# A change to a kernel

A Trainium2 kernel in raw Bass. Each change is traced through the code before it is run; then its result is given, and at the end why.

## The inputs

From the reference program:

~~~python
kernel_name = 'mk_adj_seq_d1_adj_128_027991'
_drawn_inputs = setup_inputs
def setup_inputs(seed: int = 0):
    np.random.seed(seed)
    _w = jnp.asarray
    def _rec_inputs():
        import jax
        import jax.numpy as jnp
        _gk = jax.random.key(seed)
        x = -0.003407 + 1.001 * jax.random.normal(jax.random.fold_in(_gk, 1), (3327, 128), jnp.float32)
        _a = jax.random.bernoulli(jax.random.fold_in(_gk, 2), 0.00120228, (3327, 3327))
        adj = _a.astype(jnp.int32)
        return x, adj
    x, adj = _rec_inputs()
    def _L0_gnn_setup():
        import jax, jax.numpy as jnp
        import numpy as np
        LAYER_IDX = 2
        T = 5
        K = 2
        EXP_DILATION = False
        QUANTILES = (0.25, 0.5, 0.75)
        SELF_RATIO = 0.5
        USE_SELF = True
        RESIDUAL = True
        key = jax.random.key(seed)
        kx, ka, kw = jax.random.split(key, 3)
        N, D = (1024, 128)
        x = jax.random.normal(kx, (N, D), dtype=jnp.float32)
        A = (jax.random.uniform(ka, (N, N)) < 0.05).astype(jnp.int32)
        W = jax.random.normal(kw, (D, D), dtype=jnp.float32) / np.sqrt(D).astype(np.float32)
        b = jnp.zeros((D,), dtype=jnp.float32)
        return {'x': x, 'A': A, 'W': W, 'b': b}
    _L0_gnn_all = _L0_gnn_setup()
    _L0_gnn_in = {k: v for k, v in _L0_gnn_all.items() if k in ('W', 'b', )}
    del _L0_gnn_all
    return {
        "x": x,
        "adj": adj,
        "L0_gnn_W": _L0_gnn_in["W"],
        "L0_gnn_b": _L0_gnn_in["b"],
    }
def setup_inputs(seed=0):
    import zlib
    import numpy as np
    out = dict(_drawn_inputs(seed))
    spreads = {'L0_gnn_b': (0.0, 0.1)}
    factors = {}
    for name, (base, spread) in spreads.items():
        noise = np.random.default_rng([zlib.crc32(name.encode()), seed]).standard_normal(out[name].shape)
        drawn = base * np.exp(spread * noise) if base else spread * noise
        out[name] = jnp.asarray(drawn.astype(out[name].dtype))
    for name, factor in factors.items():
        out[name] = (out[name] * factor).astype(out[name].dtype)
    return out
~~~

## The kernel

This version passes the check below. Parts that the changes do not touch are left out, as marked.

~~~python
from contextlib import ExitStack
import concourse.bass as bass
import numpy as np
from concourse import mybir
F32 = mybir.dt.float32
BF16 = mybir.dt.bfloat16
I32 = mybir.dt.int32
U32 = mybir.dt.uint32
ALU = mybir.AluOpType
ACT = mybir.ActivationFunctionType
AX = mybir.AxisListType
P = 128
GT = 6
RING = 6
BANKS = 3
AHEAD = 1
CHUNK = 3
BITS = 16
TOP = 16
LEVELS = 3
SLOTS = 12
MID = 32
BIG = float(np.finfo(np.float32).max)
NOROW = 8192
THIRD_HALF = float(np.float32(0.5) * np.float32(1.0 / 3.0))
EXPONENT = 0x7F800000
def build(nc, x, adj, W, b, flag_rows, out):
    N, D = x.shape
    assert D == P
    NW = -(-N // BITS)
    assert NW <= 256 and 8 + BITS <= 24
    NP = NW * BITS
    NT = -(-N // P)
    LAST = N - P
    NG = NT // GT
    TT = NT - NG * GT
    assert 0 < TT <= CHUNK and GT % CHUNK == 0 and GT == RING and GT % BANKS == 0 and NG >= 3
    NC = GT // CHUNK
    NF = (LEVELS + 1) * TOP + 3
    SUM = (LEVELS + 1) * TOP
    with ExitStack() as ctx:
        def sb(name, shape, dt):
            return ctx.enter_context(nc.sbuf_tensor(name, shape, dt))
        def psum(name, shape, dt=F32):
            return ctx.enter_context(nc.psum_tensor(name, shape, dt))
        def sem(name):
            return ctx.enter_context(nc.semaphore(name))
# ... lines 48 to 59 left out
        before = sb("before", [P, P], BF16)
# ... lines 61 to 67 left out
        pads = sb("pads", [P, 2, D], F32)
# ... lines 69 to 87 left out
        flags = sb("flags", [P, 3, GT], BF16)
        mid_here = sb("mid_here", [P, 1], F32)
        mid_before = sb("mid_before", [P, 1], BF16)
        place = sb("place", [P, 3, GT], F32)
        hot = sb("hot", [P, 2, GT, P], BF16)
        hot_mid = sb("hot_mid", [P, GT, MID], BF16)
        hotT = sb("hotT", [P, 2, GT * P], F32)
        exponent = sb("exponent", [P, 2, LEVELS * TOP], I32)
        col_base = sb("col_base", [P, 2, TOP], F32)
        cand = sb("cand", [P, 2, LEVELS * TOP], F32)
        cand_rest = sb("cand_rest", [P, LEVELS * TOP], F32)
        top_a = sb("top_a", [P, 8], F32)
        top_b = sb("top_b", [P, TOP], F32)
        gone = sb("gone", [P, 2], F32)
        odd = sb("odd", [P, 1], F32)
        kept = sb("kept", [P, TOP], F32)
        keys = sb("keys", [P, SLOTS], F32)
        keys0 = sb("keys0", [P, SLOTS], F32)
        missing = sb("missing", [P, SLOTS], F32)
        idx = sb("idx", [P, SLOTS], U32)
        idx_tail = sb("idx_tail", [P, SLOTS], U32)
        w_low = sb("w_low", [P, 2, 2], F32)
        ga_all = sb("ga", [P, SLOTS, D], F32)
        ga_tail = sb("ga_tail", [P, SLOTS, D], F32)
        gb = sb("gb", [P, SLOTS, D], F32)
        agg = sb("agg", [P, 2, D], F32)
        combT = sb("combT", [P, CHUNK * P], F32)
        res = sb("res", [P, NC, CHUNK, D], F32)
        mid = sb("mid", [MID, NF], F32)
        mid_exp = sb("mid_exp", [MID, LEVELS * TOP], I32)
# ... lines 118 to 155 left out
        ps_hotT = psum("ps_hotT", [P, 1024], BF16)
        ps_comb = psum("ps_comb", [P, 512])
# ... lines 158 to 173 left out
        s_sq = sem("adj_squared")
# ... lines 175 to 179 left out
        s_comp = sem("blocks_filled")
        s_idx = sem("indices_ready")
        s_pads = sem("pads_written")
        s_go = sem("gathers_issued")
        s_gath = sem("rows_gathered")
        s_gath_tail = sem("tail_rows_gathered")
        s_agg = sem("agg_ready")
        s_hps = sem("hotT_in_psum")
        s_hT = sem("hotT_copied")
        s_cps = sem("comb_in_psum")
        s_comb = sem("comb_copied")
        s_ops = sem("out_in_psum")
        s_res = sem("result_ready")
# ... lines 193 to 218 left out
        def groups(eng, front):
            front(0, GT, 0)
            front(1, GT, 1)
            with eng.Fori(2, NG) as g:
                front(g, GT, 2)
            front(NG, TT, 2)
        @block.sync
        def _(sp):
            def load(g, i, wait):
                if wait:
                    sp.wait_ge(s_sq, g * GT + (i + 1 - RING))
                t = g * GT + i
                src = adj[LAST:N, :] if isinstance(g, int) and t == NT - 1 else adj[bass.ds(t * P, P), :]
                sp.dma_start(adj_ring[i % RING][:, 0:N], src).then_inc(s_adj[i % RING], 16)
            def front(g, tiles, older):
                for i in range(tiles):
                    load(g, i, wait=older > 0)
                    if older == 0 and i == 0:
                        sp.dma_start(w_in[:], W).then_inc(s_wb, 16)
                        sp.dma_start(b_row[:], b.rearrange("(a d) -> a d", a=1)).then_inc(s_wb, 16)
                        sp.dma_start(b_col[:], b.rearrange("(d a) -> d a", a=1)).then_inc(s_wb, 16)
            groups(sp, front)
            sp.wait_ge(s_sln, 1)
            n_slow = sp.value_load(slow_n[0:1, 0:1], min_val=0, max_val=N)
            with sp.If(n_slow > 0):
                sp.dma_start(flag_rows[0:(NT - 1) * P].rearrange("(t p) -> p t", p=P),
                             slow_i[:, 0:NT - 1], allow_slow_non_contiguous=True).then_inc(s_slsc, 16)
                sp.dma_start(flag_rows[(NT - 1) * P:N].rearrange("(p a) -> p a", a=1),
                             slow_i[NT * P - N:P, NT - 1:NT], allow_slow_non_contiguous=True).then_inc(s_slsc, 16)
                sp.wait_ge(s_mwr, 16)
                sp.wait_ge(s_slsc, 32)
                sp.dma_start(slow_row, flag_rows.rearrange("(a n) -> a n", a=1)).then_inc(s_slin, 16)
                sp.dma_start(xT, x.rearrange("n d -> d n"), allow_slow_non_contiguous=True).then_inc(s_slin, 16)
                sp.wait_ge(s_slin, 32)
                with sp.Fori(0, N) as r:
                    is_slow = sp.value_load(slow_row[0:1, bass.ds(r, 1)], min_val=0, max_val=1)
                    with sp.If(is_slow > 0):
                        sp.dma_start(a_row[:, 0:N], adj[bass.ds(r, 1), :].broadcast_to([P, N])).then_inc(s_ra, 16)
                        sp.wait_ge(s_ro, 1)
                        sp.sem_clear(s_ro)
                        sp.dma_start(out[bass.ds(r, 1), :].rearrange("a d -> d a"), out_col[:],
                                     allow_slow_non_contiguous=True).then_inc(s_rw, 16)
                        sp.wait_ge(s_rw, 16)
                        sp.sem_clear(s_rw)
        @block.gpsimd
        def _(pool):
            steps = [0]
            def step(ins):
                steps[0] += 1
                ins.then_inc(s_pool_step, 1)
                pool.wait_ge(s_pool_step, steps[0])
            step(nc.gpsimd.memset(ident[:], 0.0))
            step(nc.gpsimd.affine_select(out=ident[:], in_=ident[:], compare_op=ALU.not_equal, fill=1.0, base=0,
# ... lines 272 to 275 left out
            step(nc.gpsimd.iota(word_no[:], [[1, NW]], base=0, channel_multiplier=0,
                                allow_small_or_imprecise_dtypes=True))
            nc.gpsimd.memset(ones_f[:], 1.0).then_inc(s_const, 1)
            step(nc.gpsimd.iota(dest_no[:], [[1, P]], base=1, channel_multiplier=0,
                                allow_small_or_imprecise_dtypes=True))
# ... lines 281 to 286 left out
            step(nc.gpsimd.iota(row_code[:, :, 1], [[0, NT]], base=0, channel_multiplier=1,
                                allow_small_or_imprecise_dtypes=True))
            step(nc.gpsimd.iota(row_code[:, NT - 1:NT, 1], [[0, 1]], base=LAST % 64, channel_multiplier=1,
                                allow_small_or_imprecise_dtypes=True))
            step(nc.gpsimd.memset(counts_here[:], 1.0))
            step(nc.gpsimd.memset(counts_here[0:NT * P - N, NT - 1:NT], 0.0))
            step(nc.gpsimd.memset(pads[:, 0, :], -BIG))
            step(nc.gpsimd.memset(pads[:, 1, :], BIG))
            step(nc.gpsimd.memset(ga_all[:], 0.0))
            step(nc.gpsimd.memset(ga_tail[:], 0.0))
            step(nc.gpsimd.memset(gb[:], 0.0))
            step(nc.gpsimd.memset(mid_x[:], 0.0))
            step(nc.gpsimd.iota(spread[:], [[16, 2], [1, 16], [0, 8]], base=0, channel_multiplier=-1,
                                allow_small_or_imprecise_dtypes=True))
            nc.gpsimd.iota(part_i[:], [[0, 1]], base=0, channel_multiplier=1).then_inc(s_const, 1)
            def load_x(g):
                pool.dma_start(x_grp[:], x[bass.ds(g * (GT * P), GT * P), :].rearrange("(t p) d -> p t d", p=P)
                               ).then_inc(s_x, 16)
            def back(g, tiles):
                for c in range(-(-tiles // CHUNK)):
                    pool.wait_ge(s_res, g * NC + (c + 1))
                    pool.sem_inc(s_go, 1)
                    n = min(CHUNK, tiles - c * CHUNK)
                    if tiles == GT:
                        rows = out[bass.ds(g * (GT * P) + c * CHUNK * P, n * P), :]
                        pool.dma_start(rows.rearrange("(t p) d -> p t d", p=P), res[:, c, 0:n, :]).then_inc(s_wr, 16)
                    else:
                        first = (NG * GT) * P
                        pool.dma_start(out[first:LAST + 1, :].rearrange("(t p) d -> p t d", p=P),
                                       res[:, 0, 0:TT - 1, :]).then_inc(s_wr, 16)
                        pool.dma_start(out[LAST + 1:LAST + 113, :], res[1:113, 0, TT - 1, :]).then_inc(s_wr, 16)
                        pool.dma_start(out[LAST + 113:N, :], res[113:P, 0, TT - 1, :]).then_inc(s_wr, 16)
            def front(g, tiles, older):
                if older == 2:
                    back(g - 2, GT)
                    load_x(g - 1)
                tail = tiles < GT
                if not tail and older:
                    pool.wait_ge(s_agg, g)
                    pool.sem_inc(s_go, 1)
                nc.gpsimd.tensor_copy((ga_tail if tail else ga_all)[:, SLOTS - 2:SLOTS, :], pads[:]).then_inc(s_pads, 1)
                pool.wait_ge(s_idx, g + 1)
                pool.wait_ge(s_pads, g + 1)
                pool.sem_inc(s_go, 1)
                for s in range(SLOTS):
                    nc.gpsimd.indirect_dma_start(
                        (ga_tail if tail else ga_all)[:, s, :], None, x,
                        bass.IndirectOffsetOnAxis(ap=(idx_tail if tail else idx)[:, s:s + 1], axis=0),
                        bounds_check=N - 1, oob_is_err=False).then_inc(s_gath_tail if tail else s_gath, 16)
            load_x(0)
            pool.dma_start(x_tail[:, 0:TT - 1, :],
                           x[NG * GT * P:(NT - 1) * P, :].rearrange("(t p) d -> p t d", p=P)).then_inc(s_x_tail, 16)
            pool.dma_start(x_tail[:, TT - 1, :], x[LAST:N, :]).then_inc(s_x_tail, 16)
            groups(pool, front)
            pool.wait_ge(s_midx, 1)
            nc.gpsimd.indirect_dma_start(mid_x[:], None, x, bass.IndirectOffsetOnAxis(ap=mid_row[:], axis=0),
                                         bounds_check=N - 1, oob_is_err=False).then_inc(s_mgath, 16)
            pool.wait_ge(s_midx, 2)
            pool.wait_ge(s_mpads, 1)
            for u in range(4):
                nc.gpsimd.indirect_dma_start(mid_g[:, u, :], None, x,
                                             bass.IndirectOffsetOnAxis(ap=mid_idx[:, u:u + 1], axis=0),
                                             bounds_check=N - 1, oob_is_err=False).then_inc(s_mgath, 16)
            back(NG - 1, GT)
            back(NG, TT)
            pool.wait_ge(s_mres, 1)
            pool.wait_ge(s_wr, 16 * (NG * NC + 3))
            nc.gpsimd.indirect_dma_start(out, bass.IndirectOffsetOnAxis(ap=mid_row[:], axis=0), mid_out[:], None,
                                         bounds_check=N - 1, oob_is_err=False).then_inc(s_mwr, 16)
            pool.wait_ge(s_mwr, 16)
        @block.scalar
        def _(act):
            def square(g, i, wait):
                act.wait_ge(s_adj[i % RING], g * 16 + 16)
                if wait:
                    act.wait_ge(s_words, g * GT + (i + 1 - RING))
                else:
                    act.wait_ge(s_vconst, 1)
                nc.scalar.activation(sq_ring[:, i % RING, :], adj_ring[i % RING][:], ACT.Square,
                                     accum_out=row_sum[:, bass.ds(g * GT + i, 1)]).then_inc(s_sq, 1)
            def hot_copy(g, tiles, k):
                act.wait_ge(s_hps, g * 2 + (k + 1))
                if not isinstance(g, int) or g >= 1:
                    act.wait_ge(s_cps, g * NC)
                nc.scalar.activation(hotT[:, k, 0:tiles * P], ps_hotT[:, 0:tiles * P], ACT.Copy).then_inc(s_hT, 1)
            def comb_copy(g, tiles, c):
                n = min(CHUNK, tiles - c * CHUNK) * P
                act.wait_ge(s_cps, g * NC + (c + 1))
                if not (isinstance(g, int) and g == 0 and c == 0):
                    act.wait_ge(s_ops, g * NC + c)
                nc.scalar.activation(combT[:, 0:n], ps_comb[:, 0:n], ACT.Copy).then_inc(s_comb, 1)
            def result_copy(g, tiles, c):
                n = min(CHUNK, tiles - c * CHUNK)
                act.wait_ge(s_ops, g * NC + (c + 1))
                if not isinstance(g, int) or g > 0:
                    act.wait_ge(s_wr, g * (NC * 16))
                nc.scalar.activation(res[:, c, 0:n, :], ps_out[c][:, 0:n * P].rearrange("p (t d) -> p t d", d=D),
                                     ACT.Copy).then_inc(s_res, 1)
            def front(g, tiles, older):
                for i in range(0 if older == 0 else TT, tiles):
                    square(g, i, wait=older > 0)
                    if older == 0 and i == 0:
                        act.wait_ge(s_wps, 1)
                        nc.scalar.activation(wT[:], ps_comb[:, 0:D], ACT.Copy).then_inc(s_wT, 1)
                if tiles == GT:
                    square(g + 1, 0, wait=True)
                if older == 2:
                    comb_copy(g - 2, GT, 0)
                if tiles == GT:
                    for i in range(1, TT):
                        square(g + 1, i, wait=True)
                if older == 2:
                    result_copy(g - 2, GT, 0)
                    comb_copy(g - 2, GT, 1)
                if older:
                    hot_copy(g - 1, GT, 0)
                if older == 2:
                    result_copy(g - 2, GT, 1)
                if older:
                    hot_copy(g - 1, GT, 1)
            groups(act, front)
            for u in range(4):
                last = nc.scalar.activation(mid_g[:, u, :], mid_pads[:], ACT.Copy)
            last.then_inc(s_mpads, 1)
            comb_copy(NG - 1, GT, 0)
            result_copy(NG - 1, GT, 0)
            comb_copy(NG - 1, GT, 1)
            hot_copy(NG, TT, 0)
            result_copy(NG - 1, GT, 1)
            hot_copy(NG, TT, 1)
            comb_copy(NG, TT, 0)
            result_copy(NG, TT, 0)
            act.wait_ge(s_mT, 1)
            for u in range(4):
                h, sh = u // 2, u % 2
                last = nc.scalar.activation(mid_s[:, 0, sh * 8:sh * 8 + 8, h * 16:h * 16 + 16],
# ... lines 423 to 425 left out
        def _(pe):
            pe.wait_ge(s_const, 1)
            pe.wait_ge(s_wb, 48)
            nc.tensor.transpose(ps_comb[:, 0:D], w_in[:], ident[:]).then_inc(s_wps, 1)
            pe.wait_ge(s_vconst, 1)
            def pack(g, i, wait):
                pe.wait_ge(s_sq, g * GT + (i + 1))
                if wait:
                    pe.wait_ge(s_top, g * GT + (i + 1 - BANKS))
                bank = ps_words[i % BANKS][:, 0:NW]
                nc.tensor.matmul(bank, ones_bf[0:1, :], word_no[0:1, :], start=True, stop=False)
                for k in range(BITS):
                    last = nc.tensor.matmul(bank, bit_diag[:, k, :], sq_ring[:, i % RING, k * NW:(k + 1) * NW],
                                            start=False, stop=(k == BITS - 1))
                last.then_inc(s_words, 1)
            def turn_hot(g, tiles, k):
                pe.wait_ge(s_hot, g + 1)
                if not (isinstance(g, int) and g == 0 and k == 0):
                    pe.wait_ge(s_hT, g * 2 + k)
                for i in range(tiles):
                    last = nc.tensor.transpose(ps_hotT[:, i * P:(i + 1) * P], hot[:, k, i, :], ident_bf[:])
                last.then_inc(s_hps, 1)
            def combine(g, tiles, c):
                n = min(CHUNK, tiles - c * CHUNK)
                xs = x_tail if tiles < GT else x_grp
                pe.wait_ge(s_agg, g + 1)
                pe.wait_ge(s_hT, g * 2 + 2)
                if tiles < GT:
                    pe.wait_ge(s_x_tail, 32)
                else:
                    pe.wait_ge(s_x, g * 16 + 16)
                if isinstance(g, int) and g == 0 and c == 0:
                    pe.wait_ge(s_wT, 1)
                else:
                    pe.wait_ge(s_comb, g * NC + c)
                for k in range(2):
                    nc.tensor.matmul(ps_comb[:, 0:n * P], agg[:, k, :], hotT[:, k, c * CHUNK * P:(c * CHUNK + n) * P],
                                     start=(k == 0), stop=False)
                for i in range(n):
                    last = nc.tensor.matmul(ps_comb[:, i * P:(i + 1) * P], xs[:, c * CHUNK + i, :],
                                            half_ident[:], start=False, stop=(i == n - 1))
                last.then_inc(s_cps, 1)
            def project(g, tiles, c):
                n = min(CHUNK, tiles - c * CHUNK)
                xs = x_tail if tiles < GT else x_grp
                if not isinstance(g, int) or g > 0:
                    pe.wait_ge(s_res, g * NC)
                nc.tensor.matmul(ps_out[c][:, 0:n * P], ident[:], xs[:, c * CHUNK:c * CHUNK + n, :].rearrange(
                    "p t d -> p (t d)"), start=True, stop=False)
                pe.wait_ge(s_comb, g * NC + (c + 1))
                for i in range(n):
                    nc.tensor.matmul(ps_out[c][:, i * P:(i + 1) * P], ones_f[0:1, :], b_row[:],
                                     start=False, stop=False)
                    last = nc.tensor.matmul(ps_out[c][:, i * P:(i + 1) * P], combT[:, i * P:(i + 1) * P], wT[:],
                                            start=False, stop=(i == n - 1))
                last.then_inc(s_ops, 1)
            def places(g, tiles):
                pe.wait_ge(s_flags, g + 1)
                nc.tensor.matmul(ps_place[:, :, 0:tiles], before[:], flags[:, :, 0:tiles], start=True, stop=False)
                for d in range(1, tiles):
                    nc.tensor.matmul(ps_place[:, :, d:tiles], ones_bf[:], flags[:, :, 0:tiles - d],
                                     start=False, stop=False)
                for i in range(tiles):
                    last = nc.tensor.matmul(ps_place[:, 2, i:i + 1], ones_bf[:], mid_before[:], start=False,
                                            stop=(i == tiles - 1))
                last.then_inc(s_place, 1)
            def fill_blocks(g, tiles):
                pe.wait_ge(s_hot, g + 1)
                for k in range(2):
                    for i in range(tiles):
                        nc.tensor.matmul(ps_bl[:, k, :], hot[:, k, i, :], high[:, i, 0:SUM + 1],
                                         start=(i == 0), stop=(i == tiles - 1))
                for i in range(tiles):
                    last = nc.tensor.matmul(ps_mid, hot_mid[:, i, :], high[:, i, :], start=(i == 0),
                                            stop=(i == tiles - 1))
                last.then_inc(s_comp, 1)
            def front(g, tiles, older):
                for i in range(0 if older == 0 else AHEAD, tiles):
                    pack(g, i, wait=older > 0 or i >= BANKS)
                places(g, tiles)
                if older == 2:
                    combine(g - 2, GT, 0)
                    project(g - 2, GT, 0)
                if tiles == GT:
                    pack(g + 1, 0, wait=True)
                if older == 2:
                    combine(g - 2, GT, 1)
                if older:
                    turn_hot(g - 1, GT, 0)
                if older == 2:
                    project(g - 2, GT, 1)
                if older:
                    turn_hot(g - 1, GT, 1)
                if tiles == GT:
                    for i in range(1, AHEAD):
                        pack(g + 1, i, wait=True)
                fill_blocks(g, tiles)
            groups(pe, front)
            pe.wait_ge(s_mkeys, 1)
            for h in range(2):
                nc.tensor.matmul(ps_words[0][:, h * TOP:(h + 1) * TOP], spread[:, h, :], mid_top[:],
                                 start=True, stop=True)
            nc.tensor.matmul(ps_words[0][:, 64:64 + MID], ones_f[0:MID, :], mid_ndiag[:], start=True,
                             stop=True).then_inc(s_mspread, 1)
            combine(NG - 1, GT, 0)
            project(NG - 1, GT, 0)
            combine(NG - 1, GT, 1)
            turn_hot(NG, TT, 0)
            project(NG - 1, GT, 1)
            turn_hot(NG, TT, 1)
            combine(NG, TT, 0)
            project(NG, TT, 0)
            pe.wait_ge(s_mgath, 16 * 5)
            pe.wait_ge(s_res, NG * NC)
            for u in range(4):
                last = nc.tensor.transpose(ps_mT[:, u * P:(u + 1) * P], mid_g[:, u, :], ident[:])
            last.then_inc(s_mT, 1)
            nc.tensor.matmul(ps_words[1][:, 0:MID], mid_x[:], half_ident[0:MID, 0:MID], start=True,
                             stop=True).then_inc(s_mxT, 1)
            pe.wait_ge(s_mcomb, 1)
            nc.tensor.matmul(ps_words[2][0:MID, 0:D], mid_t[:, 1, :], wT[:], start=True, stop=False)
            nc.tensor.matmul(ps_words[2][0:MID, 0:D], ones_f[0:1, 0:MID], b_row[:], start=False,
                             stop=True).then_inc(s_mops, 1)
            pe.wait_ge(s_slsum, 1)
            nc.tensor.matmul(ps_small[:, 0:1], ones_f[:], slow_sum[:], start=True, stop=True).then_inc(s_slps, 1)
            pe.wait_ge(s_sln, 1)
            n_slow = pe.value_load(slow_n[0:1, 0:1], min_val=0, max_val=N)
            with pe.If(n_slow > 0):
                pe.wait_ge(s_slin, 32)
                with pe.Fori(0, N) as r:
                    is_slow = pe.value_load(slow_row[0:1, bass.ds(r, 1)], min_val=0, max_val=1)
                    with pe.If(is_slow > 0):
                        pe.wait_ge(s_rc, 1)
                        pe.sem_clear(s_rc)
                        nc.tensor.matmul(ps_out[0][:, 0:1], wT[:], comb_col[:], start=True, stop=True).then_inc(s_rp, 1)
        @block.vector
        def _(dve):
            v = nc.vector
            steps = [0]
            def step(ins):
                steps[0] += 1
                ins.then_inc(s_step, 1)
                dve.wait_ge(s_step, steps[0])
            def restart():
                dve.sem_clear(s_step)
                steps[0] = 0
            def did(ins):
                steps[0] += 1
                ins.then_inc(s_step, 1)
                return steps[0]
            def need(n):
                dve.wait_ge(s_step, n)
            for i in range(RING):
                step(v.memset(adj_ring[i][:, N:NP], 0))
            step(v.memset(mid[:], 0.0))
            step(v.memset(mid_before[:], 0.0))
            step(v.memset(slow[:], 0.0))
            step(v.memset(fields[:], 0.0))
            dve.wait_ge(s_const, 1)
            step(v.tensor_copy(ident_bf[:], ident[:]))
            step(v.tensor_scalar(half_ident[:], ident[:], 0.5, None, ALU.mult))
            for k in range(BITS):
                last = v.tensor_scalar(bit_diag[:, k, :], ident_bf[:], float(2 ** (k + 8)), None, ALU.mult)
            last.then_inc(s_vconst, 1)
            dve.wait_ge(s_const, 2)
# ... lines 591 to 598 left out
            def list_words(g, i):
                dve.wait_ge(s_words, g * GT + (i + 1))
                dve.sem_inc(s_passed, 1)
                bank = ps_words[i % BANKS][:, 0:NW]
                step(v.max(words[:, i, 0:8], bank))
                step(v.match_replace(rest_words[:], words[:, i, 0:8], bank, -1.0))
                v.max(words[:, i, 8:16], rest_words[:]).then_inc(s_top, 1)
            def decode(g, tiles):
                w, lo, rs = words[:, 0:tiles, :], low_i[:, 0:tiles, :], rest[:, 0:tiles, :]
# ... lines 608 to 637 left out
                v.tensor_tensor(flags[:, 2, 0:tiles], li, up, ALU.subtract).then_inc(s_flags, 1)
            def assign(g, tiles):
                dve.wait_ge(s_place, g + 1)
                pl = place[:, :, 0:tiles]
                step(v.scalar_tensor_tensor(out=pl, in0=ps_place[:, :, 0:tiles], scalar=1.0,
                                            in1=flags[:, :, 0:tiles], op0=ALU.add, op1=ALU.mult))
                if not isinstance(g, int) or g > 0:
                    dve.wait_ge(s_hps, g * 2)
                for k in range(2):
                    for i in range(tiles):
                        v.tensor_scalar(hot[:, k, i, :], dest_no[:], place[:, k, i:i + 1], None, ALU.is_equal)
                for i in range(tiles):
                    last = v.tensor_scalar(hot_mid[:, i, :], dest_no[:, 0:MID], place[:, 2, i:i + 1], None,
                                           ALU.is_equal)
                last.then_inc(s_hot, 1)
                here = did(v.tensor_reduce(mid_here[:], flags[:, 2, 0:tiles], AX.X, ALU.add))
                sl = slow[:, bass.ds(g * GT, tiles)]
                step(v.scalar_tensor_tensor(out=sl, in0=place[:, 0, 0:tiles], scalar=float(P), in1=sl,
                                            op0=ALU.is_gt, op1=ALU.max))
                did(v.tensor_tensor(mid_before[:], mid_before[:], mid_here[:], ALU.add))
                step(v.scalar_tensor_tensor(out=sl, in0=place[:, 1, 0:tiles], scalar=float(P), in1=sl,
                                            op0=ALU.is_gt, op1=ALU.max))
                step(v.scalar_tensor_tensor(out=sl, in0=place[:, 2, 0:tiles], scalar=float(MID), in1=sl,
                                            op0=ALU.is_gt, op1=ALU.max))
            def columns(ex, base, cd, hb, number):
                did(v.tensor_scalar(ex, hb.bitcast(I32), 23, None, ALU.logical_shift_right))
                step(v.tensor_scalar(base, number, float(1 - NW * (127 + 8)), None, ALU.add))
                return did(v.scalar_tensor_tensor(
                    out=cd.rearrange("p (l t) -> p l t", t=TOP), in0=ex.rearrange("p (l t) -> p l t", t=TOP),
                    scalar=float(NW), in1=base.unsqueeze(1).broadcast_to([base.shape[0], LEVELS, TOP]),
                    op0=ALU.mult, op1=ALU.add))
            def block_indices(g, tail):
                dve.wait_ge(s_comp, g + 1)
                out_idx = idx_tail if tail else idx
                wl = w_low[:, int(tail), :]
                n = ps_bl[:, 1, SUM:SUM + 1]
                did(v.tensor_tensor(mid[:], mid[:], ps_mid, ALU.add))
                columns(exponent[:, 1, :], col_base[:, 1, :], cand[:, 1, :], ps_bl[:, 1, 0:LEVELS * TOP],
                        ps_bl[:, 1, LEVELS * TOP:SUM])
                both = columns(exponent[:, 0, :], col_base[:, 0, :], cand[:, 0, :], ps_bl[:, 0, 0:LEVELS * TOP],
                               ps_bl[:, 0, LEVELS * TOP:SUM])
                b8 = did(v.max(top_b[:, 0:8], cand[:, 1, :]))
                g0 = did(v.tensor_scalar(gone[:, 0:1], n, 8.0, 3.0, ALU.is_ge, ALU.add))
                need(b8)
                b_rest = did(v.match_replace(cand_rest[:], top_b[:, 0:8], cand[:, 1, :], -1e6))
                need(g0)
                g1 = did(v.scalar_tensor_tensor(out=gone[:, 1:2], in0=n, scalar=10.0, in1=gone[:, 0:1], op0=ALU.is_ge,
                                                op1=ALU.add))
                need(b_rest)
                b16 = did(v.max(top_b[:, 8:16], cand_rest[:]))
                need(both)
                a8 = did(v.max(top_a[:], cand[:, 0, :]))
                need(max(b16, g1))
                kp = did(v.scalar_tensor_tensor(out=kept[:], in0=slot_no[:], scalar=gone[:, 1:2], in1=top_b[:],
                                                op0=ALU.not_equal, op1=ALU.mult))
                od = did(v.scalar_tensor_tensor(out=odd[:], in0=gone[:, 1:2], scalar=-2.0, in1=n, op0=ALU.mult,
                                                op1=ALU.add))
                need(a8)
                ky = did(v.tensor_copy(keys[:, 0:4].rearrange("p (a c) -> p a c", a=2),
                                  top_a[:, 1:7].rearrange("p (a c) -> p a c", a=2)[:, :, 0:2]))
                need(max(kp, od))
                k0 = did(v.tensor_scalar(kept[:, 0:1], kept[:, 0:1], odd[:, 0:1], None, ALU.mult))
                did(v.tensor_scalar(wl[:, 0:1], n, 9.0, THIRD_HALF, ALU.is_ge, ALU.mult))
                need(k0)
                k8 = did(v.max(keys[:, 4:12], kept[:]))
                did(v.tensor_scalar(wl[:, 1:2], n, 9.0, THIRD_HALF, ALU.is_lt, ALU.mult))
                need(k8)
                step(v.tensor_scalar(keys0[:], keys[:], 0.0, -1.0, ALU.max, ALU.add))
                step(v.tensor_scalar(missing[:], keys[:], 0.0, float(NOROW + 1), ALU.is_le, ALU.mult))
                if not tail and (not isinstance(g, int) or g > 0):
                    dve.wait_ge(s_gath, g * (SLOTS * 16))
                v.tensor_tensor(out_idx[:], keys0[:], missing[:], ALU.add).then_inc(s_idx, 1)
            def low_high(dst_lo, dst_hi, a, c):
                if dst_lo is not None:
                    did(v.tensor_tensor(dst_lo, a, c, ALU.min))
                if dst_hi is not None:
                    did(v.tensor_tensor(dst_hi, a, c, ALU.max))
            def layer_done():
                dve.wait_ge(s_step, steps[0])
            def sort_and_pool(g, tail):
                if tail:
                    dve.wait_ge(s_gath_tail, SLOTS * 16)
                else:
                    dve.wait_ge(s_gath, g * (SLOTS * 16) + SLOTS * 16)
                ga = ga_tail if tail else ga_all
                wl = w_low[:, int(tail), :]
                pa = ga[:].rearrange("p (a c) d -> p a c d", c=2)
                pb = gb[:].rearrange("p (a c) d -> p a c d", c=2)
                low_high(pb[:, :, 0, :], pb[:, :, 1, :], pa[:, :, 0, :], pa[:, :, 1, :])
                layer_done()
                qa = ga[:].rearrange("p (q h c) d -> p q h (c d)", q=3, h=2)
                qb = gb[:].rearrange("p (q h c) d -> p q h (c d)", q=3, h=2)
                low_high(qa[:, :, 0, :], qa[:, :, 1, :], qb[:, :, 0, :], qb[:, :, 1, :])
                layer_done()
                la = ga[:].rearrange("p (q l) d -> p q l d", q=3)
                lb = gb[:].rearrange("p (q l) d -> p q l d", q=3)
                low_high(lb[:, :, 1, :], lb[:, :, 2, :], la[:, :, 1, :], la[:, :, 2, :])
                layer_done()
                A, B = ga[:, 4:12, :], gb[:, 4:12, :]
                low_high(None, B[:, 4, :], A[:, 0, :], A[:, 4, :])
                low_high(B[:, 3, :], None, A[:, 3, :], A[:, 7, :])
                low_high(A[:, 1:3, :], A[:, 5:7, :], B[:, 1:3, :], B[:, 5:7, :])
                layer_done()
                low_high(B[:, 2, :], A[:, 4, :], A[:, 2, :], B[:, 4, :])
                low_high(A[:, 3, :], B[:, 5, :], B[:, 3, :], A[:, 5, :])
                layer_done()
                low_high(B[:, 1, :], A[:, 2, :], A[:, 1, :], B[:, 2, :])
                low_high(B[:, 3, :], None, A[:, 3, :], A[:, 4, :])
                low_high(A[:, 5, :], None, B[:, 5, :], A[:, 6, :])
                layer_done()
                if not isinstance(g, int) or g > 0:
                    dve.wait_ge(s_cps, g * NC)
                a0, a1 = agg[:, 0, :], agg[:, 1, :]
                w = THIRD_HALF
                step(v.tensor_scalar(a0, ga[:, 0, :], w, None, ALU.mult))
                step(v.tensor_scalar(a1, B[:, 1, :], wl[:, 0:1], None, ALU.mult))
                step(v.scalar_tensor_tensor(out=a0, in0=gb[:, 1, :], scalar=w, in1=a0, op0=ALU.mult, op1=ALU.add))
                step(v.scalar_tensor_tensor(out=a1, in0=A[:, 2, :], scalar=wl[:, 1:2], in1=a1,
                                            op0=ALU.mult, op1=ALU.add))
                step(v.scalar_tensor_tensor(out=a0, in0=gb[:, 2, :], scalar=w, in1=a0, op0=ALU.mult, op1=ALU.add))
                step(v.scalar_tensor_tensor(out=a1, in0=B[:, 3, :], scalar=w, in1=a1, op0=ALU.mult, op1=ALU.add))
                v.scalar_tensor_tensor(out=a1, in0=A[:, 5, :], scalar=w, in1=a1, op0=ALU.mult,
                                       op1=ALU.add).then_inc(s_agg, 1)
            def front(g, tiles, older):
                restart()
                for i in range(tiles):
                    list_words(g, i)
                decode(g, tiles)
                if older and tiles == GT:
                    sort_and_pool(g - 1, False)
                assign(g, tiles)
                block_indices(g, tiles < GT)
            groups(dve, front)
            n = mid[:, SUM:SUM + 1]
            columns(mid_exp[:], mid_base[:], mid_cand[:], mid[:, 0:LEVELS * TOP], mid[:, LEVELS * TOP:SUM])
            layer_done()
            step(v.max(mid_list[:, 0:8], mid_cand[:]))
            step(v.match_replace(mid_crest[:], mid_list[:, 0:8], mid_cand[:], -1e6))
            step(v.max(mid_list[:, 8:16], mid_crest[:]))
# ... lines 777 to 801 left out
            step(last)
            step(v.tensor_reduce(mid_idxf[:], mid_sel[:], AX.X, ALU.add))
            v.tensor_copy(mid_idx[:], mid_idxf[:]).then_inc(s_midx, 1)
            n_all = ps_words[0][:, 64:64 + MID]
            for q, (edge, op) in enumerate(((13.0, ALU.is_ge), (13.0, ALU.is_lt), (15.0, ALU.is_lt), (15.0, ALU.is_ge))):
                step(v.tensor_scalar(mid_w[:, q, :], n_all, edge, THIRD_HALF, op, ALU.mult))
            sort_and_pool(NG - 1, False)
            sort_and_pool(NG, True)
            dve.wait_ge(s_mS, 1)
            home = [0]
            def lines(buf, start, groups_, gstep, run):
                a = mid_s[:, buf, :, :]
                if groups_ == 1:
                    return a[:, start:start + run, :]
                if run == 1:
                    return a[:, start:start + (groups_ - 1) * gstep + 1:gstep, :]
                end = start + groups_ * gstep
                if end <= TOP:
                    return a[:, start:end, :].rearrange("p (g r) m -> p g r m", g=groups_)[:, :, 0:run, :]
                lead = gstep - run
                return a[:, start - lead:start + (groups_ - 1) * gstep + run, :].rearrange(
                    "p (g r) m -> p g r m", g=groups_)[:, :, lead:gstep, :]
            def layer(pairs, copies):
                src, dst = home[0], 1 - home[0]
                for lo, hi, g_, st, run in pairs:
                    low_high(lines(dst, lo, g_, st, run), lines(dst, hi, g_, st, run),
                             lines(src, lo, g_, st, run), lines(src, hi, g_, st, run))
                for at, g_, st, run in copies:
                    v.tensor_copy(lines(dst, at, g_, st, run), lines(src, at, g_, st, run)).then_inc(s_step, 1)
                    steps[0] += 1
                layer_done()
                home[0] = dst
# ... lines 834 to 922 left out
_INS = ["x", "adj", "L0_gnn_W", "L0_gnn_b"]
def kernel(**inputs):
# ... lines 925 to 928 left out
    for name in _INS:
        a = np.ascontiguousarray(inputs[name])
        arrays[f"in_{name}"] = a
        args.append(nc.dram_tensor(f"in_{name}", a.shape, mybir.dt.from_np(a.dtype), kind="ExternalInput").ap())
    rows, feats = arrays["in_x"].shape
    args.append(nc.dram_tensor("flag_rows", (rows,), I32, kind="Internal").ap())
    args.append(nc.dram_tensor("out_0", (rows, feats), F32, kind="ExternalOutput").ap())
# ... lines 936 to 939 left out
~~~

## The check

Each version is built for the chip and then run in the instruction-level simulator with its race detector on. The run must end, and the outputs must be finite and agree with the reference within bounds. A version can fail by a data race, a semaphore race, a deadlock, NaN or inf, wrong values, a read of memory that it has not written, or a refusal by the build. The simulator fills memory that was never written with NaN and refuses most reads of bytes that still belong to an earlier tile. The race detector takes semaphore waits and drains, with what follows from them, as order. Queue order serves between TensorE's matmuls and transposes, except in the row-tile case below; on another engine it does not order a compute instruction's write after an earlier compute instruction's read, whatever the distance. It also counts as data races, when nothing orders them, two engines on one PSUM bank and 32-partition quadrant, reads included; two matmuls from different row tiles of one tiling mode into one bank and quadrant; and two Pool instructions in which different Q7 cores both read or both write the same 16 partitions, the cores being counted from each operand's start partition. A wait on an engine's compute instruction covers its earlier compute instructions. Most reads of SBUF or PSUM bytes last written under another tensor's name are refused, padding included.

## Change 1, to the kernel above

~~~diff
--- before.py
+++ after.py
@@ -13,7 +13,7 @@
 GT = 6
 RING = 6
 BANKS = 3
-AHEAD = 1
+IN_FLIGHT = 3
 CHUNK = 3
 BITS = 16
 TOP = 16
@@ -91,7 +91,7 @@
         place = sb("place", [P, 3, GT], F32)
         hot = sb("hot", [P, 2, GT, P], BF16)
         hot_mid = sb("hot_mid", [P, GT, MID], BF16)
-        hotT = sb("hotT", [P, 2, GT * P], F32)
+        hotT = sb("hotT", [P, 2, 2, GT * P], F32)
         exponent = sb("exponent", [P, 2, LEVELS * TOP], I32)
         col_base = sb("col_base", [P, 2, TOP], F32)
         cand = sb("cand", [P, 2, LEVELS * TOP], F32)
@@ -106,9 +106,11 @@
         missing = sb("missing", [P, SLOTS], F32)
         idx = sb("idx", [P, SLOTS], U32)
         idx_tail = sb("idx_tail", [P, SLOTS], U32)
-        w_low = sb("w_low", [P, 2, 2], F32)
-        ga_all = sb("ga", [P, SLOTS, D], F32)
-        ga_tail = sb("ga_tail", [P, SLOTS, D], F32)
+        w_new = sb("w_new", [P, 2], F32)
+        w_low = sb("w_low", [P, 2], F32)
+        gathered = sb("gathered", [P, SLOTS, D], F32)
+        gathered_tail = sb("gathered_tail", [P, SLOTS, D], F32)
+        ga = sb("ga", [P, SLOTS, D], F32)
         gb = sb("gb", [P, SLOTS, D], F32)
         agg = sb("agg", [P, 2, D], F32)
         combT = sb("combT", [P, CHUNK * P], F32)
@@ -183,6 +185,7 @@
         s_go = sem("gathers_issued")
         s_gath = sem("rows_gathered")
         s_gath_tail = sem("tail_rows_gathered")
+        s_first = sem("slots_read")
         s_agg = sem("agg_ready")
         s_hps = sem("hotT_in_psum")
         s_hT = sem("hotT_copied")
@@ -225,8 +228,8 @@
         @block.sync
         def _(sp):
             def load(g, i, wait):
-                if wait:
-                    sp.wait_ge(s_sq, g * GT + (i + 1 - RING))
+                if wait or i >= IN_FLIGHT:
+                    sp.wait_ge(s_sq, g * GT + (i + 1 - IN_FLIGHT))
                 t = g * GT + i
                 src = adj[LAST:N, :] if isinstance(g, int) and t == NT - 1 else adj[bass.ds(t * P, P), :]
                 sp.dma_start(adj_ring[i % RING][:, 0:N], src).then_inc(s_adj[i % RING], 16)
@@ -292,9 +295,9 @@
             step(nc.gpsimd.memset(counts_here[0:NT * P - N, NT - 1:NT], 0.0))
             step(nc.gpsimd.memset(pads[:, 0, :], -BIG))
             step(nc.gpsimd.memset(pads[:, 1, :], BIG))
-            step(nc.gpsimd.memset(ga_all[:], 0.0))
-            step(nc.gpsimd.memset(ga_tail[:], 0.0))
-            step(nc.gpsimd.memset(gb[:], 0.0))
+            for slots in (gathered, gathered_tail):
+                step(nc.gpsimd.memset(slots[:], 0.0))
+                step(nc.gpsimd.tensor_copy(slots[:, SLOTS - 2:SLOTS, :], pads[:]))
             step(nc.gpsimd.memset(mid_x[:], 0.0))
             step(nc.gpsimd.iota(spread[:], [[16, 2], [1, 16], [0, 8]], base=0, channel_multiplier=-1,
                                 allow_small_or_imprecise_dtypes=True))
@@ -317,22 +320,23 @@
                         pool.dma_start(out[LAST + 1:LAST + 113, :], res[1:113, 0, TT - 1, :]).then_inc(s_wr, 16)
                         pool.dma_start(out[LAST + 113:N, :], res[113:P, 0, TT - 1, :]).then_inc(s_wr, 16)
             def front(g, tiles, older):
+                tail = tiles < GT
+                slots, indices, landed = (gathered_tail, idx_tail, s_gath_tail) if tail else (gathered, idx, s_gath)
+                if older and not tail:
+                    pool.wait_ge(s_first, g)
+                    pool.sem_inc(s_go, 1)
+                    nc.gpsimd.tensor_copy(slots[:, SLOTS - 2:SLOTS, :], pads[:]).then_inc(s_pads, 1)
+                    pool.wait_ge(s_pads, g)
+                pool.wait_ge(s_idx, g + 1)
+                pool.sem_inc(s_go, 1)
+                for s in range(SLOTS):
+                    nc.gpsimd.indirect_dma_start(
+                        slots[:, s, :], None, x,
+                        bass.IndirectOffsetOnAxis(ap=indices[:, s:s + 1], axis=0),
+                        bounds_check=N - 1, oob_is_err=False).then_inc(landed, 16)
                 if older == 2:
                     back(g - 2, GT)
                     load_x(g - 1)
-                tail = tiles < GT
-                if not tail and older:
-                    pool.wait_ge(s_agg, g)
-                    pool.sem_inc(s_go, 1)
-                nc.gpsimd.tensor_copy((ga_tail if tail else ga_all)[:, SLOTS - 2:SLOTS, :], pads[:]).then_inc(s_pads, 1)
-                pool.wait_ge(s_idx, g + 1)
-                pool.wait_ge(s_pads, g + 1)
-                pool.sem_inc(s_go, 1)
-                for s in range(SLOTS):
-                    nc.gpsimd.indirect_dma_start(
-                        (ga_tail if tail else ga_all)[:, s, :], None, x,
-                        bass.IndirectOffsetOnAxis(ap=(idx_tail if tail else idx)[:, s:s + 1], axis=0),
-                        bounds_check=N - 1, oob_is_err=False).then_inc(s_gath_tail if tail else s_gath, 16)
             load_x(0)
             pool.dma_start(x_tail[:, 0:TT - 1, :],
                            x[NG * GT * P:(NT - 1) * P, :].rearrange("(t p) d -> p t d", p=P)).then_inc(s_x_tail, 16)
@@ -366,9 +370,10 @@
                                      accum_out=row_sum[:, bass.ds(g * GT + i, 1)]).then_inc(s_sq, 1)
             def hot_copy(g, tiles, k):
                 act.wait_ge(s_hps, g * 2 + (k + 1))
-                if not isinstance(g, int) or g >= 1:
-                    act.wait_ge(s_cps, g * NC)
-                nc.scalar.activation(hotT[:, k, 0:tiles * P], ps_hotT[:, 0:tiles * P], ACT.Copy).then_inc(s_hT, 1)
+                if not isinstance(g, int) or g >= 2:
+                    act.wait_ge(s_cps, g * NC - NC)
+                nc.scalar.activation(hotT[:, bass.ds(g % 2, 1), k, 0:tiles * P].rearrange("p o n -> p (o n)"),
+                                     ps_hotT[:, 0:tiles * P], ACT.Copy).then_inc(s_hT, 1)
             def comb_copy(g, tiles, c):
                 n = min(CHUNK, tiles - c * CHUNK) * P
                 act.wait_ge(s_cps, g * NC + (c + 1))
@@ -398,12 +403,10 @@
                 if older == 2:
                     result_copy(g - 2, GT, 0)
                     comb_copy(g - 2, GT, 1)
-                if older:
-                    hot_copy(g - 1, GT, 0)
+                hot_copy(g, tiles, 0)
                 if older == 2:
                     result_copy(g - 2, GT, 1)
-                if older:
-                    hot_copy(g - 1, GT, 1)
+                hot_copy(g, tiles, 1)
             groups(act, front)
             for u in range(4):
                 last = nc.scalar.activation(mid_g[:, u, :], mid_pads[:], ACT.Copy)
@@ -411,9 +414,7 @@
             comb_copy(NG - 1, GT, 0)
             result_copy(NG - 1, GT, 0)
             comb_copy(NG - 1, GT, 1)
-            hot_copy(NG, TT, 0)
             result_copy(NG - 1, GT, 1)
-            hot_copy(NG, TT, 1)
             comb_copy(NG, TT, 0)
             result_copy(NG, TT, 0)
             act.wait_ge(s_mT, 1)
@@ -459,7 +460,8 @@
                 else:
                     pe.wait_ge(s_comb, g * NC + c)
                 for k in range(2):
-                    nc.tensor.matmul(ps_comb[:, 0:n * P], agg[:, k, :], hotT[:, k, c * CHUNK * P:(c * CHUNK + n) * P],
+                    part = hotT[:, bass.ds(g % 2, 1), k, c * CHUNK * P:(c * CHUNK + n) * P]
+                    nc.tensor.matmul(ps_comb[:, 0:n * P], agg[:, k, :], part.rearrange("p o n -> p (o n)"),
                                      start=(k == 0), stop=False)
                 for i in range(n):
                     last = nc.tensor.matmul(ps_comb[:, i * P:(i + 1) * P], xs[:, c * CHUNK + i, :],
@@ -500,26 +502,23 @@
                                             stop=(i == tiles - 1))
                 last.then_inc(s_comp, 1)
             def front(g, tiles, older):
-                for i in range(0 if older == 0 else AHEAD, tiles):
+                for i in range(0 if older == 0 else TT, tiles):
                     pack(g, i, wait=older > 0 or i >= BANKS)
                 places(g, tiles)
+                if tiles == GT:
+                    pack(g + 1, 0, wait=True)
+                fill_blocks(g, tiles)
+                if tiles == GT:
+                    for i in range(1, TT):
+                        pack(g + 1, i, wait=True)
                 if older == 2:
                     combine(g - 2, GT, 0)
                     project(g - 2, GT, 0)
-                if tiles == GT:
-                    pack(g + 1, 0, wait=True)
-                if older == 2:
                     combine(g - 2, GT, 1)
-                if older:
-                    turn_hot(g - 1, GT, 0)
+                turn_hot(g, tiles, 0)
                 if older == 2:
                     project(g - 2, GT, 1)
-                if older:
-                    turn_hot(g - 1, GT, 1)
-                if tiles == GT:
-                    for i in range(1, AHEAD):
-                        pack(g + 1, i, wait=True)
-                fill_blocks(g, tiles)
+                turn_hot(g, tiles, 1)
             groups(pe, front)
             pe.wait_ge(s_mkeys, 1)
             for h in range(2):
@@ -530,9 +529,7 @@
             combine(NG - 1, GT, 0)
             project(NG - 1, GT, 0)
             combine(NG - 1, GT, 1)
-            turn_hot(NG, TT, 0)
             project(NG - 1, GT, 1)
-            turn_hot(NG, TT, 1)
             combine(NG, TT, 0)
             project(NG, TT, 0)
             pe.wait_ge(s_mgath, 16 * 5)
@@ -581,6 +578,7 @@
             step(v.memset(mid_before[:], 0.0))
             step(v.memset(slow[:], 0.0))
             step(v.memset(fields[:], 0.0))
+            step(v.memset(w_new[:], 0.0))
             dve.wait_ge(s_const, 1)
             step(v.tensor_copy(ident_bf[:], ident[:]))
             step(v.tensor_scalar(half_ident[:], ident[:], 0.5, None, ALU.mult))
@@ -669,8 +667,9 @@
             def block_indices(g, tail):
                 dve.wait_ge(s_comp, g + 1)
                 out_idx = idx_tail if tail else idx
-                wl = w_low[:, int(tail), :]
+                wl = w_new
                 n = ps_bl[:, 1, SUM:SUM + 1]
+                old = did(v.tensor_copy(w_low[:], w_new[:]))
                 did(v.tensor_tensor(mid[:], mid[:], ps_mid, ALU.add))
                 columns(exponent[:, 1, :], col_base[:, 1, :], cand[:, 1, :], ps_bl[:, 1, 0:LEVELS * TOP],
                         ps_bl[:, 1, LEVELS * TOP:SUM])
@@ -714,17 +713,17 @@
                     did(v.tensor_tensor(dst_hi, a, c, ALU.max))
             def layer_done():
                 dve.wait_ge(s_step, steps[0])
-            def sort_and_pool(g, tail):
+            def first_layer(g, tail):
                 if tail:
                     dve.wait_ge(s_gath_tail, SLOTS * 16)
                 else:
                     dve.wait_ge(s_gath, g * (SLOTS * 16) + SLOTS * 16)
-                ga = ga_tail if tail else ga_all
-                wl = w_low[:, int(tail), :]
-                pa = ga[:].rearrange("p (a c) d -> p a c d", c=2)
+                pa = (gathered_tail if tail else gathered)[:].rearrange("p (a c) d -> p a c d", c=2)
                 pb = gb[:].rearrange("p (a c) d -> p a c d", c=2)
-                low_high(pb[:, :, 0, :], pb[:, :, 1, :], pa[:, :, 0, :], pa[:, :, 1, :])
-                layer_done()
+                did(v.tensor_tensor(pb[:, :, 0, :], pa[:, :, 0, :], pa[:, :, 1, :], ALU.min))
+                step(v.tensor_tensor(pb[:, :, 1, :], pa[:, :, 0, :], pa[:, :, 1, :], ALU.max))
+                dve.sem_inc(s_first, 1)
+            def sort_and_pool(g, wl):
                 qa = ga[:].rearrange("p (q h c) d -> p q h (c d)", q=3, h=2)
                 qb = gb[:].rearrange("p (q h c) d -> p q h (c d)", q=3, h=2)
                 low_high(qa[:, :, 0, :], qa[:, :, 1, :], qb[:, :, 0, :], qb[:, :, 1, :])
@@ -763,10 +762,12 @@
                 for i in range(tiles):
                     list_words(g, i)
                 decode(g, tiles)
+                assign(g, tiles)
                 if older and tiles == GT:
-                    sort_and_pool(g - 1, False)
-                assign(g, tiles)
+                    first_layer(g - 1, False)
                 block_indices(g, tiles < GT)
+                if older and tiles == GT:
+                    sort_and_pool(g - 1, w_low)
             groups(dve, front)
             n = mid[:, SUM:SUM + 1]
             columns(mid_exp[:], mid_base[:], mid_cand[:], mid[:, 0:LEVELS * TOP], mid[:, LEVELS * TOP:SUM])
@@ -805,8 +806,10 @@
             n_all = ps_words[0][:, 64:64 + MID]
             for q, (edge, op) in enumerate(((13.0, ALU.is_ge), (13.0, ALU.is_lt), (15.0, ALU.is_lt), (15.0, ALU.is_ge))):
                 step(v.tensor_scalar(mid_w[:, q, :], n_all, edge, THIRD_HALF, op, ALU.mult))
-            sort_and_pool(NG - 1, False)
-            sort_and_pool(NG, True)
+            first_layer(NG - 1, False)
+            sort_and_pool(NG - 1, w_low)
+            first_layer(NG, True)
+            sort_and_pool(NG, w_new)
             dve.wait_ge(s_mS, 1)
             home = [0]
             def lines(buf, start, groups_, gstep, run):
~~~

### Trace

1. The hunks, in order:
   - Constants: `AHEAD` goes, `IN_FLIGHT = 3` comes.
   - `hotT` gains a buffer dimension of 2.
   - `w_low` becomes `[P, 2]` beside a new `w_new`. `ga_all`/`ga_tail` become `gathered`/`gathered_tail`, and a separate `ga` is added.
   - Semaphore `s_first` is new.
   - SP `load` waits on `s_sq` with distance 3.
   - Pool set-up: the pads are copied into both slot buffers, and the memset of `gb` goes.
   - Pool `front`: the gathers come before `back`, and the `s_agg` wait becomes `s_first`.
   - ACT `hot_copy`: double buffering, `s_cps` wait at `g * NC - NC`, called for `g` instead of `g - 1`. The final calls go.
   - PE `combine` reads `hotT` by `g % 2`.
   - PE `front`: new order, with `TT` packs ahead. The final `turn_hot` calls go.
   - DVE: `w_new` memset, `w_low` copy, `first_layer` split off, `assign` moved before the sort, new final calls.

2. Sizes: N = 3327, so `NW` = 208, `NP` = 3328, `NT` = 26, `LAST` = 3199, `NG` = 4, `TT` = 2, `NC` = 2. The fronts are g = 0 (older 0), g = 1 (older 1), g = 2 and 3 in the loop (older 2), and g = 4 with 2 tiles.

3. SP loads. `sp.wait_ge(s_sq, g * GT + (i + 1 - IN_FLIGHT))`: load (0,3) waits for 1, load (1,0) for 4, load (2,0) for 10. Can a ring slot be overwritten before it is squared? Tile t reuses the slot of tile t-6, whose square is number t-5; the wait is for t-2, which is stronger. Can it starve ACT? The square of tile t needs load t, which needs only square t-3. Both questions close.

4. Slot buffers. `gathered` is cleared, then its last two slots are written, each by `step`, which waits for completion. Gather 0 follows on Pool after `s_idx` reaches 1. In front 1 Pool waits `s_first` 1, copies the pads, waits `s_pads` 1, waits `s_idx` 2, then gathers. `first_layer(0)` reads `gathered` after `s_gath` 192, waits both instructions out, then does `dve.sem_inc(s_first, 1)`. The overwrite is therefore ordered after the read, and `s_pads` counts 1, 2, 3 for g = 1, 2, 3. DVE reaches `first_layer(0)` before `block_indices(1)`, so Pool's wait for `s_first` does not depend on `s_idx` 2. No cycle here.

5. Does anything read `gb` or `ga` before a write? `pb[:, :, 0, :]` and `pb[:, :, 1, :]` together cover all 12 slots of `gb`. The layer `qa` from `qb` covers all of `ga`, with q=3, h=2, c=2. Every later read is of those bytes, so dropping the memset is harmless.

6. Weights. `block_indices` copies `w_new` to `w_low` before it rewrites `w_new`. The first overwrite comes after `need(max(kp, od))`, whose values exceed `old`, so the copy has been waited for. `w_new` is cleared at the start with a `step`. At front 1, `w_low` holds group 0's weights for `sort_and_pool(0, w_low)`. At the end `w_low` holds group 3's and `w_new` group 4's. That agrees.

7. `hot` and `hotT` in fronts 0 and 1. PE runs `fill_blocks(0)` after `s_hot` 1, then `turn_hot(0, 6, 0)` and, after `s_hT` 1, `turn_hot(0, 6, 1)`. ACT runs `hot_copy(0, 6, 0)` on `s_hps` 1 and the second copy on 2. `assign(1)` waits `s_hps` 2 before it rewrites `hot`. That wait also covers `fill_blocks(0)`, which is earlier on PE. Group 1 uses the other half of `hotT`. Group 2 waits for `s_cps` 2, which is both combines of group 0. The slice `[P, 1, n]` merges to `[P, n]` with a single element step along the partition, legal for ACT and PE.

8. PE fronts 0 and 1 against ACT. Front 0: packs 0 to 5, `places(0)`, `pack(1, 0)` (needs `s_sq` 7), `fill_blocks(0)`, `pack(1, 1)` (needs `s_sq` 8), turns. ACT front 0: squares 0 to 5, `square(1, 0)`, `square(1, 1)`, then hot copies. With older 0 nothing stands between the two ahead squares. In front 1, PE packs (1,2) to (1,5), then (2,0) and (2,1), needing `s_sq` 13 and 14. ACT gives them before `hot_copy(1)`. No block.

9. Front 2 is where `older == 2` begins. What stands between the two ahead squares on ACT? The unchanged code reads:
   - `square(g + 1, 0, wait=True)`
   - `if older == 2: comb_copy(g - 2, GT, 0)`
   - `for i in range(1, TT): square(g + 1, i, wait=True)`

   At g = 2: squares (2,2) to (2,5) bring `s_sq` to 18, `square(3, 0)` to 19, then `comb_copy(0, 6, 0)` executes `act.wait_ge(s_cps, g * NC + (c + 1))`, a wait for 1. Only after it comes `square(3, 1)`, which would bring `s_sq` to 20.

10. PE at g = 2: packs (2,2) to (2,5), `places(2)`, `pack(3, 0)` on `s_sq` 19, `fill_blocks(2)`, then `for i in range(1, TT): pack(g + 1, i, wait=True)`, which is `pack(3, 1)`. It begins with `pe.wait_ge(s_sq, g * GT + (i + 1))`, a wait for 18 + 2 = 20. `combine(0, 6, 0)` is placed after this line.

11. Could `s_cps` reach 1 by another route? Its increment is `last.then_inc(s_cps, 1)` in `combine`. The early transpose into `ps_comb` increments `s_wps` instead. Neither front 0 nor front 1 calls `combine`, so `s_cps` is 0. Could `s_sq` reach 20 otherwise? Only `square` increments it, and ACT's instruction stream stands at the wait. The Trainium skill's architecture page says that each engine has its own instruction stream and that engines synchronize only through semaphores, so nothing passes the blocked wait on either queue.

12. The cycle is thus: ACT waits for `s_cps` 1 from `combine(0, 6, 0)`; PE waits for `s_sq` 20 from `square(3, 1)`; each producer is behind the other's wait. In the earlier code, with `AHEAD` = 1, PE packed only (g+1, 0) ahead and packed (g+1, 1) in the next front, after `combine`, so ACT's order was harmless. The new range to `TT` and the later place of `combine` bring the block together.

13. Remaining places. `ps_bl` is rewritten by `fill_blocks(1)` after `s_hot` 2, which DVE gives after `block_indices(0)` has read it. Pool's `load_x(g - 1)` still follows `back(g - 2)`, which waits for both results of that group. SBUF grows by about 12 KiB a partition (6144 bytes for `hotT` and 6144 for `ga`); several large buffers are left out, so no total can be formed. `decode` is partly left out; its place before `assign` is unchanged.

14. Weighing: fronts 0 and 1 show no race or unwritten read in the printed lines. The space total and the register-indexed slices are small residual risks. The cycle in front 2 does not depend on timing, because both waits are unmet on every schedule. The forecast is a deadlock between ACT and PE in the first loop trip, at `s_cps` 1 against `s_sq` 20.

Verdict before the run: it deadlocks (chance of passing: 2 in 100).

### Result

The version deadlocked.

~~~text
DeadlockException: Deadlock detected!
simulate(): machine quiescent with 12 timeline(s) still parked — deadlock:
  Core 0: ACT waits for PE, PE waits for ACT.
  The program has branches, so an instruction said to be still to come may never run.
  Core 0: ACT is stuck at I-637 (EventSemaphore, just before kernel.py:382): comb_in_psum (Sem130) is 0 and must be >= 1. PE I-1311 (Matmult, kernel.py:467) would add 1, but comes 28 instructions after I-1260, where PE is stuck; 6 more instructions would add to it.
  Core 0: PE is stuck at I-1260 (RegisterAlu, just before kernel.py:437): adj_squared (Sem114) is 19 and must be >= 20. ACT I-581 (Activation, kernel.py:369) adds 1 on each pass of its loop, and ACT is stuck in that loop at I-637; 5 more instructions would add to it.
  Core 0: SP is stuck at I-2671 (Fuse
~~~

## Trying a fix

Steps 9 to 12 found this: ACT waits for `comb_in_psum` 1, PE for `adj_squared` 20 with 19 given. A repair must order `square(g + 1, 1)` before `comb_copy(g - 2, GT, 0)`. Moving it on ACT keeps the change's early packs on PE.

~~~diff
--- before.py
+++ after.py
@@ -396,9 +396,9 @@
                 if tiles == GT:
                     square(g + 1, 0, wait=True)
-                if older == 2:
-                    comb_copy(g - 2, GT, 0)
                 if tiles == GT:
                     for i in range(1, TT):
                         square(g + 1, i, wait=True)
+                if older == 2:
+                    comb_copy(g - 2, GT, 0)
                 if older == 2:
                     result_copy(g - 2, GT, 0)
~~~

`square(3, 1)` needs only `s_words` 14, given by `pack(2, 1)` one front earlier, so `s_sq` reaches 20 and PE arrives at `combine(0, GT, 0)`. Front 3 repeats this with `s_words` 20. In the tail, `hot_copy(4, TT, 0)` needs `s_cps` 6, which `combine(2, GT, 1)` gives before `turn_hot(4, TT, 1)`. No count or buffer changes. Left-out lines and the loop-indexed `hotT` slices, never exercised by `combine` so far, remain the risk; a pass is likely. Chance of passing: 88 in 100.

The patched version passed the check.

The run confirms that the patched version ends with correct outputs and no reported race; it was not run on a chip. The patch cures the fault and keeps the early packs. It gives up starting `comb_copy(g - 2, GT, 0)` between the two ahead squares. The sentence that a repair must order `square(g + 1, 1)` before `comb_copy(g - 2, GT, 0)` is too strict: moving `pack(g + 1, 1)` behind `combine(g - 2, GT, 0)` on PE would break the same cycle, though this is untested. The forecast's "needs only `s_words` 14" is false: `square` also waits for `s_adj`, whose load needs `s_sq` 17.

## Why change 1 failed

The deciding rule is from the Trainium skill's architecture page: each engine runs its own instruction stream, and they synchronize only by semaphores. The order is from the code. Before the change, the second pack of a group came one front later, behind `combine`, so the same ACT lines were harmless. A chip would hang as well, since the skill's page on hangs names unsatisfiable semaphore waits as a cause (not run on a chip).

The trace in hindsight. Steps 9 to 12 hold and decided it. The patched version settles a doubt of step 14 for the simulator: the `g % 2` slices are accepted there, and the `s_first`, `w_low` and `hotT` changes of steps 4, 6 and 7, which that version keeps, raise no fault. Step 13 rested on left-out buffers for the total and said so. The inside of `decode` is partly unseen.

To carry over. When work-ahead on one engine is lengthened or moved before a producer, walk the partner engine's order for each kind of trip, the first full one and the tail included, and check that each increment the ahead work needs comes before the partner's wait on that producer.
